# A change to a kernel

A Trainium2 kernel in Tile. Each change is traced through the code before it is run; then its result is given, and at the end why.

## The inputs

From the reference program:

~~~python
kernel_name = 'mk_sandwich_d1_jaxref_r8_a41854'
_drawn_inputs = setup_inputs
def setup_inputs(seed: int=0):
    np.random.seed(seed)
    _w = jnp.asarray
    def _L0_attn_setup():
        import jax, jax.numpy as jnp
        import numpy as np
        from jax import lax
        D_MODEL = 128
        STATE_DIM = 64
        BATCH = 4
        SEQ_LEN = 1024
        def _cayley_eigenvalues(a_params, n):
            half = n // 2
            a_full = jnp.zeros((n,), dtype=a_params.dtype)
            a_full = a_full.at[1:half + 1].set(a_params)
            a_full = a_full.at[half + 1:].set(-a_params[::-1][:n - half - 1])
            a_hat = jnp.fft.fft(a_full)
            omega = jnp.imag(a_hat)
            ones = jnp.ones_like(omega)
            num = lax.complex(ones, -omega)
            den = lax.complex(ones, omega)
            return num / den
        key = jax.random.key(seed)
        k1, k2, k3, k4 = jax.random.split(key, 4)
        u = jax.random.normal(k1, (BATCH, SEQ_LEN, D_MODEL), dtype=jnp.float32)
        a_params = jax.random.normal(k2, (STATE_DIM // 2,), dtype=jnp.float32) * 0.1
        B_w = jax.random.normal(k3, (STATE_DIM, D_MODEL), dtype=jnp.float32) / np.sqrt(D_MODEL)
        C_w = jax.random.normal(k4, (D_MODEL, STATE_DIM), dtype=jnp.float32) / np.sqrt(STATE_DIM)
        D = jnp.ones((D_MODEL,), dtype=jnp.float32)
        return {'u': u, 'a_params': a_params, 'B_w': B_w, 'C_w': C_w, 'D': D}
    _L0_attn_in = _L0_attn_setup()
    def _L0_ffn_setup():
        import jax, jax.numpy as jnp
        import numpy as np
        B, S, H = (2, 128, 128)
        E, F = (8, 512)
        GATE_TEMP = 0.1
        key = jax.random.key(seed)
        ks = jax.random.split(key, 6)
        s_h = 1.0 / np.sqrt(H)
        s_f = 1.0 / np.sqrt(F)
        return {'hidden_states': jax.random.normal(ks[0], (B, S, H), dtype=jnp.float32), 'w_router': jax.random.normal(ks[1], (H, E), dtype=jnp.float32) * s_h, 'w_gating': jax.random.normal(ks[2], (H, E), dtype=jnp.float32) * s_h, 'w_gate': jax.random.normal(ks[3], (E, H, F), dtype=jnp.float32) * s_h, 'w_up': jax.random.normal(ks[4], (E, H, F), dtype=jnp.float32) * s_h, 'w_down': jax.random.normal(ks[5], (E, F, H), dtype=jnp.float32) * s_f}
    _L0_ffn_in = _L0_ffn_setup()
    _d = {'L0_attn_u': _L0_attn_in['u'], 'L0_attn_a_params': _L0_attn_in['a_params'], 'L0_attn_B_w': _L0_attn_in['B_w'], 'L0_attn_C_w': _L0_attn_in['C_w'], 'L0_attn_D': _L0_attn_in['D'], 'L0_ffn_w_router': _L0_ffn_in['w_router'], 'L0_ffn_w_gating': _L0_ffn_in['w_gating'], 'L0_ffn_w_gate': _L0_ffn_in['w_gate'], 'L0_ffn_w_up': _L0_ffn_in['w_up'], 'L0_ffn_w_down': _L0_ffn_in['w_down']}
    _x0 = _d['L0_attn_u']
    _d['L0_attn_u'] = jax.random.normal(jax.random.fold_in(jax.random.key(seed), 1), (16, 512, 128), dtype=_x0.dtype)
    del _x0
    return _d
def setup_inputs(seed=0):
    import zlib
    import numpy as np
    out = dict(_drawn_inputs(seed))
    spreads = {'L0_attn_D': (1.0, 0.2)}
    factors = {}
    for name, (base, spread) in spreads.items():
        noise = np.random.default_rng([zlib.crc32(name.encode()), seed]).standard_normal(out[name].shape)
        drawn = base * np.exp(spread * noise) if base else spread * noise
        out[name] = jnp.asarray(drawn.astype(out[name].dtype))
    for name, factor in factors.items():
        out[name] = (out[name] * factor).astype(out[name].dtype)
    return out
~~~

## The kernel

This version passes the check below. Lines that stand in the diff are not repeated here, as marked.

~~~python
import math
from contextlib import ExitStack
import numpy as np
import concourse.bass as bass
import concourse.tile as tile
from concourse import mybir
from concourse._compat import with_exitstack
from concourse.masks import make_identity
F32 = mybir.dt.float32
F32R = mybir.dt.float32r
AF = mybir.ActivationFunctionType
ALU = mybir.AluOpType
AX = mybir.AxisListType
PSUM = bass.MemoryType.PSUM
DRAM = bass.MemoryType.DRAM
P = 128
T = 512
NT = T // P
D = 128
N = 64
E = 8
F = 512
NF = F // P
LAG = 3
LN_EPS = 1e-5
def sine_table():
    m = np.arange(N // 2)[:, None]
    j = (np.arange(2 * N) % N)[None, :]
    def sine(k):
        return np.where(k % (N // 2) == 0, 0.0, np.sin(2.0 * np.pi * (k % N) / N))
    return np.ascontiguousarray(-(sine(j * (m + 1)) + sine(j * m)).astype(np.float32))
# ... lines 32 to 42 stand in the diff
    ps_g = pool("ps_g", 2, space=PSUM)
    ps_u = pool("ps_u", 2, space=PSUM)
# ... lines 45 to 175 stand in the diff
                out=scr[:, :, q].rearrange("j k m -> k j m"),
# ... lines 177 to 318 stand in the diff
        mv, rs = ln_rstd(s6)
# ... lines 320 to 334 stand in the diff
    def up(n):
        b, e, fc = n // 32, n // 4 % 8, n % 4
# ... lines 337 to 423 stand in the diff
]
def kernel(**inputs):
    import concourse.bacc as _bacc
    from concourse.bass_utils import run_bass_kernel_spmd as _run
    nc = _bacc.Bacc("TRN2", target_bir_lowering=False, num_devices=1)
    arrays, args = {}, []
    for name in _INS + ["sines"]:
        a = np.ascontiguousarray(inputs[name]) if name in inputs else sine_table()
        arrays[f"in_{name}_dram"] = a
        args.append(
            nc.dram_tensor(f"in_{name}_dram", a.shape, mybir.dt.from_np(a.dtype), kind="ExternalInput").ap()
        )
    shape = tuple(inputs["L0_attn_u"].shape)
    args.append(nc.dram_tensor("out_0_dram", shape, F32, kind="ExternalOutput").ap())
    with tile.TileContext(nc) as tc:
        sandwich(tc, *args)
    r = _run(nc, [arrays], core_ids=[0])
    return r.results[0]["out_0_dram"]
~~~

## The check

Each version is built for the chip and then run in the instruction-level simulator with its race detector on. The run must end, and the outputs must be finite and agree with the reference within bounds. A version can fail by a data race, a semaphore race, a deadlock, NaN or inf, wrong values, a read of memory that it has not written, or a refusal by the build. The simulator fills memory that was never written with NaN and refuses most reads of bytes that still belong to an earlier tile. Tile gives a tile its slot at its first write; tiles of one tag take their slots in the order in which the code first writes them, while other ready work may be reordered; a deadlock over slots is found when the kernel is built.

## Change 1, to the kernel above

~~~diff
--- before.py
+++ after.py
@@ -32,11 +32,11 @@
 @with_exitstack
 def sandwich(ctx, tc, x, a_params, B_w, C_w, Dv, w_router, w_gating, w_gate, w_up, w_down, sines, out):
     nc = tc.nc
+    vec, act, pe, gp = nc.vector, nc.scalar, nc.tensor, nc.gpsimd
     NB = x.shape[0]
     pool = lambda name, bufs, **k: ctx.enter_context(tc.tile_pool(name=name, bufs=bufs, **k))
     const = pool("const", 1)
-    stage = pool("stage", 2)
-    fe2 = pool("fe2", 2)
+    fe = pool("fe", 1)
     small = pool("small", 3)
     hp = pool("h", 3)
     dram = pool("dram", 2, space=DRAM)
@@ -45,131 +45,147 @@
     ps_d = pool("ps_d", 2, space=PSUM)
     ps_f = pool("ps_f", 2, space=PSUM)
     ctx.enter_context(tc.manual_schedule())
+    def on_pe(b):
+        return b == 0 or b == NB - 1
     xts = {}
     def load_x(b):
-        xt = fe2.tile([P, NT, D], F32, name=f"xt{b}", tag="xt", bufs=2)
-        nc.sync.dma_start(out=xt, in_=x[b].rearrange("(c p) d -> p c d", p=P))
-        xts[b] = xt
+        xts[b] = fe.tile([P, NT, D], F32, name=f"xt{b}", tag="xt", bufs=2)
+        nc.sync.dma_start(out=xts[b], in_=x[b].rearrange("(c p) d -> p c d", p=P))
+    raw = {}
+    def load_w(e):
+        if e < 3:
+            gu = fe.tile([P, 2, T], F32, name=f"wgu{e}", tag="cwb", bufs=5)
+            ts = [gu[:, 0], gu[:, 1]]
+        else:
+            ts = [fe.tile([P, F], F32, name=f"w{k}{e}", tag="raw", bufs=4) for k in "gu"]
+        ts.append(fe.tile([P, F], F32, name=f"wd{e}", tag="raw", bufs=4))
+        nc.sync.dma_start(out=ts[0], in_=w_gate[e])
+        nc.sync.dma_start(out=ts[1], in_=w_up[e])
+        nc.sync.dma_start(
+            out=ts[2].rearrange("p (fc h) -> p fc h", fc=NF), in_=w_down[e].rearrange("(fc p) h -> p fc h", p=P)
+        )
+        raw[e] = ts
+    W = {}
+    def split_w(e, k, eng):
+        src = raw[e][k]
+        hi = const.tile([P, F], F32R, name=f"w{'gud'[k]}h{e}")
+        lo = const.tile([P, F], F32R, name=f"w{'gud'[k]}l{e}")
+        act.copy(hi, src)
+        eng.tensor_tensor(lo, src, hi.bitcast(F32), ALU.subtract)
+        W[k, e] = (hi, lo)
+    st = const.tile([N // 2, P], F32, name="st")
+    act.dma_start(out=st, in_=sines)
+    av = const.tile([N // 2, 1], F32, name="av")
+    act.dma_start(out=av, in_=a_params.unsqueeze(1))
     load_x(0)
-    st = const.tile([N // 2, P], F32, name="st")
-    nc.scalar.dma_start(out=st, in_=sines)
-    av = const.tile([N // 2, 1], F32, name="av")
-    nc.scalar.dma_start(out=av, in_=a_params.unsqueeze(1))
     bw = const.tile([P, D], F32, name="bw")
     cw2 = const.tile([D, 2, N], F32, name="cw2")
     for i in range(2):
-        nc.scalar.dma_start(out=bw[N * i : N * i + N], in_=B_w)
-        nc.scalar.dma_start(out=cw2[:, i], in_=C_w)
+        act.dma_start(out=bw[N * i : N * i + N], in_=B_w)
+        act.dma_start(out=cw2[:, i], in_=C_w)
     dbc = const.tile([P, D], F32, name="dbc")
-    nc.scalar.dma_start(out=dbc, in_=Dv.partition_broadcast(P))
+    act.dma_start(out=dbc, in_=Dv.partition_broadcast(P))
     wrg = const.tile([D, 2, E], F32, name="wrg")
-    nc.scalar.dma_start(out=wrg[:, 0], in_=w_router)
-    nc.scalar.dma_start(out=wrg[:, 1], in_=w_gating)
+    act.dma_start(out=wrg[:, 0], in_=w_router)
+    act.dma_start(out=wrg[:, 1], in_=w_gating)
+    for e in range(3):
+        load_w(e)
     ident = const.tile([P, P], F32, name="ident")
     make_identity(nc, ident)
     neghalf = const.tile([P, NT], F32, name="neghalf")
-    nc.gpsimd.memset(neghalf, -0.5)
+    gp.memset(neghalf, -0.5)
+    zero = const.tile([P, 1], F32, name="zero")
+    gp.memset(zero, 0.0)
     bases = const.tile([P, NT, 2, E], F32, name="bases")
-    nc.gpsimd.memset(bases[:, :, 0], math.e)
-    nc.gpsimd.memset(bases[:, :, 1], math.exp(10.0))
+    gp.memset(bases[:, :, 0], math.e)
+    gp.memset(bases[:, :, 1], math.exp(10.0))
     cwp = []
     for i in range(2):
         t = const.tile([P, NT, 32], F32, name=f"cwp{i}")
-        nc.gpsimd.memset(t, 0.0)
+        gp.memset(t, 0.0)
         cwp.append(t)
-    zero = const.tile([P, 1], F32, name="zero")
-    nc.gpsimd.memset(zero, 0.0)
-    raw = {}
-    def load_w(e):
-        ts = []
-        for nm, src in (("g", w_gate[e]), ("u", w_up[e])):
-            t = stage.tile([P, F], F32, name=f"w{nm}{e}", tag="raw", bufs=4)
-            nc.sync.dma_start(out=t, in_=src)
-            ts.append(t)
-        t = stage.tile([P, NF, D], F32, name=f"wd{e}", tag="raw", bufs=4)
-        nc.sync.dma_start(out=t, in_=w_down[e].rearrange("(fc p) h -> p fc h", p=P))
-        ts.append(t.rearrange("p fc h -> p (fc h)"))
-        raw[e] = ts
-    W = {}
-    def split_w(e, k):
-        nm = "gud"[k]
-        src = raw[e][k]
-        hi = const.tile([P, F], F32R, name=f"w{nm}h{e}")
-        lo = const.tile([P, F], F32R, name=f"w{nm}l{e}")
-        nc.scalar.copy(hi, src)
-        nc.gpsimd.tensor_tensor(lo, src, hi.bitcast(F32), ALU.subtract)
-        W[nm, e] = (hi, lo)
     tre = const.tile([P, T], F32, name="tre")
+    tim = fe.tile([P, T], F32, name="tim", tag="oo")
+    vec.memset(tre[:N, 0:1], 1.0)
+    vec.memset(tre[N:, 0:1], 0.0)
+    vec.memset(tim[:N, 0:1], 0.0)
+    vec.memset(tim[N:, 0:1], -1.0)
     def rotations():
-        tim = fe2.tile([P, T], F32, name="tim", tag="oo", bufs=1)
-        tmps = fe2.tile([P, T], F32, name="rtmp", tag="ob", bufs=1)
+        tmps = fe.tile([P, T], F32, name="rtmp", tag="ob")
         tmp, tm2 = tmps[:, : T // 2], tmps[:, T // 2 :]
         om = ps_f.tile([P, 1], F32, name="om", tag="f")
-        nc.tensor.matmul(om, st, av, start=True, stop=True)
-        v = nc.vector
-        nc.vector.memset(tre[:N, 0:1], 1.0)
-        nc.vector.memset(tre[N:, 0:1], 0.0)
-        nc.vector.memset(tim[:N, 0:1], 0.0)
-        nc.vector.memset(tim[N:, 0:1], -1.0)
+        pe.matmul(om, st, av, start=True, stop=True)
         oms = small.tile([P, 1], F32, name="oms", bufs=1)
-        v.tensor_copy(oms, om)
+        vec.tensor_copy(oms, om)
         den = small.tile([P, 1], F32, name="den", bufs=1)
-        v.tensor_scalar(den, oms, oms, 1.0, ALU.mult, ALU.add)
+        vec.tensor_scalar(den, oms, oms, 1.0, ALU.mult, ALU.add)
+        yield
         rd = small.tile([P, 1], F32, name="rd", bufs=1)
-        v.reciprocal(rd, den)
+        vec.reciprocal(rd, den)
+        yield
         z = small.tile([P, 2], F32, name="z0", tag="z", bufs=2)
-        v.tensor_scalar(z[:, 0:1], rd, 2.0, -1.0, ALU.mult, ALU.add)
-        v.scalar_tensor_tensor(z[:, 1:2], oms, -2.0, rd, ALU.mult, ALU.mult)
-        w = 1
+        vec.tensor_scalar(z[:, 0:1], rd, 2.0, -1.0, ALU.mult, ALU.add)
+        vec.scalar_tensor_tensor(z[:, 1:2], oms, -2.0, rd, ALU.mult, ALU.mult)
+        yield
+        w, k = 1, 0
         while w < T:
             zr, zi = z[:, 0:1], z[:, 1:2]
             last = 2 * w >= T
-            v.tensor_scalar(tmp[:, :w], tim[:, :w], zi, None, ALU.mult)
-            v.scalar_tensor_tensor(tre[:, w : 2 * w], tre[:, :w], zr, tmp[:, :w], ALU.mult, ALU.subtract)
             if not last:
-                v.tensor_scalar(tm2[:, :w], tim[:, :w], zr, None, ALU.mult)
-                v.scalar_tensor_tensor(tim[:, w : 2 * w], tre[:, :w], zi, tm2[:, :w], ALU.mult, ALU.add)
                 sq = small.tile([P, 2], F32, name="sq", bufs=2)
-                v.tensor_tensor(sq, z, z, ALU.mult)
-                zn = small.tile([P, 2], F32, name="zn", bufs=2)
-                v.tensor_tensor(zn[:, 0:1], sq[:, 0:1], sq[:, 1:2], ALU.subtract)
-                v.scalar_tensor_tensor(zn[:, 1:2], zr, 2.0, zi, ALU.mult, ALU.mult)
-                m = small.tile([P, 1], F32, name="m", bufs=2)
-                v.tensor_tensor(sq, zn, zn, ALU.mult)
-                v.tensor_tensor(m, sq[:, 0:1], sq[:, 1:2], ALU.add)
-                v.tensor_scalar(m, m, -0.5, 1.5, ALU.mult, ALU.add)
-                z = small.tile([P, 2], F32, name="z1", tag="z", bufs=2)
-                v.tensor_scalar(z, zn, m, None, ALU.mult)
-            w *= 2
+                zn = small.tile([P, 2], F32, name="zn", tag="z", bufs=2)
+                vec.tensor_tensor(sq, z, z, ALU.mult)
+                vec.scalar_tensor_tensor(zn[:, 1:2], zr, 2.0, zi, ALU.mult, ALU.mult)
+            vec.tensor_scalar(tmp[:, :w], tim[:, :w], zi, None, ALU.mult)
+            if not last:
+                vec.tensor_scalar(tm2[:, :w], tim[:, :w], zr, None, ALU.mult)
+                vec.tensor_tensor(zn[:, 0:1], sq[:, 0:1], sq[:, 1:2], ALU.subtract)
+            vec.scalar_tensor_tensor(tre[:, w : 2 * w], tre[:, :w], zr, tmp[:, :w], ALU.mult, ALU.subtract)
+            yield
+            if not last:
+                vec.scalar_tensor_tensor(tim[:, w : 2 * w], tre[:, :w], zi, tm2[:, :w], ALU.mult, ALU.add)
+                z = zn
+                if k % 3 == 2:
+                    sq = small.tile([P, 2], F32, name="sq", bufs=2)
+                    m = small.tile([P, 1], F32, name="m", bufs=1)
+                    vec.tensor_tensor(sq, z, z, ALU.mult)
+                    vec.tensor_tensor(m, sq[:, 0:1], sq[:, 1:2], ALU.add)
+                    vec.tensor_scalar(m, m, -0.5, 1.5, ALU.mult, ALU.add)
+                    z = small.tile([P, 2], F32, name="z1", tag="z", bufs=2)
+                    vec.tensor_scalar(z, zn, m, None, ALU.mult)
+                yield
+            w, k = 2 * w, k + 1
     bT = const.tile([D, P], F32, name="bT")
     cT = const.tile([P, D], F32, name="cT")
     def transposed_weights():
         pb = ps_f.tile([P, P], F32, name="pb", tag="f")
-        nc.tensor.transpose(pb, bw, ident)
-        nc.scalar.copy(bT, pb)
+        pe.transpose(pb, bw, ident)
+        act.copy(bT, pb)
         pc = ps_f.tile([P, P], F32, name="pc", tag="f")
-        nc.tensor.transpose(pc, cw2.rearrange("d i n -> d (i n)"), ident)
-        nc.scalar.copy(cT, pc)
+        pe.transpose(pc, cw2.rearrange("d i n -> d (i n)"), ident)
+        act.copy(cT, pc)
     def ln_stats(views):
         s6 = small.tile([P, NT, 6], F32, name="s6")
         for c in range(NT):
-            nc.vector.bn_stats(s6[:, c], views[c])
+            vec.bn_stats(s6[:, c], views[c])
         return s6
     def ln_rstd(s6):
         mv = small.tile([P, NT, 2], F32, name="mv")
         for c in range(NT):
-            nc.vector.bn_aggr(mv[:, c], s6[:, c])
+            vec.bn_aggr(mv[:, c], s6[:, c])
         ve = small.tile([P, NT], F32, name="ve")
-        nc.vector.tensor_scalar(ve, mv[:, :, 1], LN_EPS, None, ALU.add)
+        vec.tensor_scalar(ve, mv[:, :, 1], LN_EPS, None, ALU.add)
         rs = small.tile([P, NT], F32, name="rs")
-        nc.gpsimd.tensor_tensor(rs, ve, neghalf, ALU.pow)
+        gp.tensor_tensor(rs, ve, neghalf, ALU.pow)
         return mv, rs
     def ln_norm(outs, views, mv, rs):
         for c in range(NT):
-            nc.vector.tensor_scalar(outs[c], views[c], mv[:, c, 0:1], rs[:, c : c + 1], ALU.subtract, ALU.mult)
-    def to_features_write(src, name):
-        blk = fe2.tile([P, 4, NT, 32], F32, name=f"blk_{name}", tag="blk", bufs=1)
-        nc.vector.transpose(blk, src.rearrange("p c (j k) -> p j c k", j=4))
+            vec.tensor_scalar(outs[c], views[c], mv[:, c, 0:1], rs[:, c : c + 1], ALU.subtract, ALU.mult)
+    def tiles(t):
+        return [t[:, c] for c in range(NT)]
+    def features_write(src, name):
+        blk = fe.tile([P, 4, NT, 32], F32, name=f"blk_{name}", tag="blk")
+        vec.transpose(blk, src.rearrange("p c (j k) -> p j c k", j=4))
         scr = dram.tile([4, 32, 4, P], F32, name=f"scr_{name}", tag="scr", bufs=3)
         for q in range(4):
             nc.sync.dma_start(
@@ -177,142 +193,160 @@
                 in_=blk[32 * q : 32 * q + 32].rearrange("p j c k -> p j (c k)"),
             )
         return scr
-    def to_features_read(scr, name):
-        t = fe2.tile([D, T], F32, name=f"ft_{name}", tag="ft", bufs=1)
+    def features_read(scr, name):
+        t = fe.tile([D, T], F32, name=f"ft_{name}", tag="ft")
         nc.sync.dma_start(out=t, in_=scr.rearrange("j k q m -> (j k) (q m)"))
+        return t
+    def features_pe(src, name):
+        ps = ps_f.tile([D, T], F32, name=f"fp_{name}", tag="f")
+        for c in range(NT):
+            pe.transpose(ps[:, P * c : P * c + P], src[:, c], ident)
+        return ps
+    def features(src, name, direct):
+        if direct:
+            ps = features_pe(src, name)
+            yield
+            t = fe.tile([D, T], F32, name=f"ft_{name}", tag="ft")
+            act.copy(t, ps)
+            yield
+            return t
+        scr = features_write(src, name)
+        t = features_read(scr, name)
+        for _ in range(3):
+            yield
         return t
     blocks = {}
     def front(b):
         xt = xts[b]
-        if b + 1 < NB:
+        if 0 < b < NB - 1:
             load_x(b + 1)
-        s6 = ln_stats([xt[:, c] for c in range(NT)])
+        s6 = ln_stats(tiles(xt))
         yield
         mv, rs = ln_rstd(s6)
         yield
-        u = fe2.tile([P, NT, D], F32, name=f"u{b}", tag="u")
-        ln_norm([u[:, c] for c in range(NT)], [xt[:, c] for c in range(NT)], mv, rs)
-        yield
-        scr = to_features_write(u, f"u{b}")
-        uT = to_features_read(scr, f"u{b}")
-        du = fe2.tile([P, NT, D], F32, name=f"du{b}", tag="du", bufs=1)
-        nc.gpsimd.tensor_tensor(du, u, dbc.unsqueeze(1).broadcast_to([P, NT, D]), ALU.mult)
-        yield
-        yield
-        yield
+        u = fe.tile([P, NT, D], F32, name=f"u{b}", tag="u")
+        ln_norm(tiles(u), tiles(xt), mv, rs)
+        yield
+        du = fe.tile([P, NT, D], F32, name=f"du{b}", tag="du")
+        gp.tensor_tensor(du, u, dbc.unsqueeze(1).broadcast_to([P, NT, D]), ALU.mult)
+        uT = yield from features(u, f"u{b}", on_pe(b))
         bu = ps_f.tile([P, T], F32, name=f"bu{b}", tag="f")
-        nc.tensor.matmul(bu, bT, uT, start=True, stop=True)
-        yield
-        v = fe2.tile([P, T], F32, name=f"v{b}", tag="v", bufs=1)
-        tv = "p (c q i) -> p c q i"
-        nc.vector.tensor_tensor(
-            v.rearrange(tv, q=4, i=32),
-            bu.rearrange("p (q c i) -> p c q i", q=4, i=32),
-            tre.rearrange(tv, q=4, i=32),
-            ALU.mult,
-        )
-        yield
-        nc.vector.tensor_tensor_scan(v, v, zero.broadcast_to([P, T]), 0.0, ALU.add, ALU.add)
-        yield
-        nc.gpsimd.tensor_tensor(v, v, tre, ALU.mult)
+        pe.matmul(bu, bT, uT, start=True, stop=True)
+        yield
+        v = fe.tile([P, T], F32, name=f"v{b}", tag="v")
+        if on_pe(b):
+            vec.tensor_tensor(v, bu, tre, ALU.mult)
+        else:
+            tv = "p (c q i) -> p c q i"
+            vec.tensor_tensor(
+                v.rearrange(tv, q=4, i=32),
+                bu.rearrange("p (q c i) -> p c q i", q=4, i=32),
+                tre.rearrange(tv, q=4, i=32),
+                ALU.mult,
+            )
+        yield
+        vec.tensor_tensor_scan(v, v, zero.broadcast_to([P, T]), 0.0, ALU.add, ALU.add)
+        yield
+        (vec if b == 0 else gp).tensor_tensor(v, v, tre, ALU.mult)
         yield
         yp = ps_f.tile([P, NT, D], F32, name=f"yp{b}", tag="f")
         for c in range(NT):
-            nc.tensor.matmul(yp[:, c], v[:, P * c : P * c + P], cT, start=True, stop=True)
-        yield
-        y = du
-        nc.vector.tensor_tensor(y, yp, du, ALU.add)
-        yield
-        s6 = ln_stats([y[:, c] for c in range(NT)])
+            pe.matmul(yp[:, c], v[:, P * c : P * c + P], cT, start=True, stop=True)
+        yield
+        vec.tensor_tensor(du, yp, du, ALU.add)
+        yield
+        s6 = ln_stats(tiles(du))
         yield
         mv, rs = ln_rstd(s6)
         yield
-        yn = y
-        ln_norm([yn[:, c] for c in range(NT)], [y[:, c] for c in range(NT)], mv, rs)
-        yield
-        x2 = fe2.tile([P, NT, D], F32, name=f"x2{b}", tag="x2", bufs=2)
-        nc.gpsimd.tensor_tensor(x2, xt, yn, ALU.add)
-        yield
-        s6 = ln_stats([x2[:, c] for c in range(NT)])
+        ln_norm(tiles(du), tiles(du), mv, rs)
+        yield
+        x2 = fe.tile([P, NT, D], F32, name=f"x2{b}", tag="x2", bufs=2)
+        (vec if b == 0 else gp).tensor_tensor(x2, xt, du, ALU.add)
+        yield
+        s6 = ln_stats(tiles(x2))
         yield
         mv, rs = ln_rstd(s6)
         yield
-        xn = fe2.tile([P, NT, D], F32, name=f"xn{b}", tag="u")
-        ln_norm([xn[:, c] for c in range(NT)], [x2[:, c] for c in range(NT)], mv, rs)
-        yield
-        scr = to_features_write(xn, f"x{b}")
-        xT = to_features_read(scr, f"x{b}")
-        yield
-        yield
-        yield
-        xh = fe2.tile([D, T], F32R, name=f"xh{b}", tag="xh")
-        nc.scalar.copy(xh, xT)
-        lg = ps_f.tile([P, NT, 2, E], F32, name=f"lg{b}", tag="f")
-        for c in range(NT):
-            nc.tensor.matmul(lg[:, c], xT[:, P * c : P * c + P], wrg.rearrange("d g e -> d (g e)"), start=True, stop=True)
-        yield
-        xl = fe2.tile([D, T], F32R, name=f"xl{b}", tag="xl")
-        nc.vector.tensor_tensor(xl, xT, xh.bitcast(F32), ALU.subtract)
+        xn = fe.tile([P, NT, D], F32, name=f"xn{b}", tag="u")
+        ln_norm(tiles(xn), tiles(x2), mv, rs)
+        yield
+        xT = yield from features(xn, f"x{b}", on_pe(b))
+        xh = fe.tile([D, T], F32R, name=f"xh{b}", tag="xh", bufs=2)
+        act.copy(xh, xT)
+        yield
+        xl = fe.tile([D, T], F32R, name=f"xl{b}", tag="xl", bufs=2)
+        vec.tensor_tensor(xl, xT, xh.bitcast(F32), ALU.subtract)
+        blocks[b] = dict(xh=xh, xl=xl, x2=x2, xT=xT)
+    def route(b):
         G2 = NT * 2
-        lgv = lg.rearrange("p c g e -> p (c g) e")
-        mx = small.tile([P, G2], F32, name="mx")
-        nc.vector.tensor_reduce(mx, lgv, AX.X, ALU.max)
-        z = small.tile([P, G2, E], F32, name="lz")
-        nc.vector.tensor_tensor(z, lgv, mx.unsqueeze(2).broadcast_to([P, G2, E]), ALU.subtract)
-        ez = small.tile([P, G2, E], F32, name="ez")
-        nc.gpsimd.tensor_tensor(ez, bases.rearrange("p c g e -> p (c g) e"), z, ALU.pow)
-        yield
-        sm = small.tile([P, G2], F32, name="sm")
-        nc.vector.tensor_reduce(sm, ez, AX.X, ALU.add)
-        rc = small.tile([P, G2], F32, name="rc")
-        nc.vector.reciprocal(rc, sm)
-        pr = small.tile([P, NT, 2, E], F32, name="pr")
-        nc.vector.tensor_tensor(
-            pr.rearrange("p c g e -> p (c g) e"), ez, rc.unsqueeze(2).broadcast_to([P, G2, E]), ALU.mult
-        )
-        yield
-        cw0 = small.tile([P, NT, E], F32, name="cw0")
-        nc.vector.tensor_tensor(cw0, pr[:, :, 0], pr[:, :, 1], ALU.mult)
-        cs = small.tile([P, NT], F32, name="cs")
-        nc.vector.tensor_reduce(cs, cw0, AX.X, ALU.add)
-        nc.vector.tensor_scalar(cs, cs, 1e-9, None, ALU.add)
-        cr = small.tile([P, NT], F32, name="cr")
-        nc.vector.reciprocal(cr, cs)
+        xT = blocks[b]["xT"]
+        lg = ps_f.tile([P, G2, E], F32, name=f"lg{b}", tag="f")
+        for c in range(NT):
+            pe.matmul(
+                lg[:, 2 * c : 2 * c + 2], xT[:, P * c : P * c + P], wrg.rearrange("d g e -> d (g e)"),
+                start=True, stop=True,
+            )
+        yield
+        bc = lambda t, n: t.unsqueeze(2).broadcast_to([P, n, E])
+        mx = small.tile([P, G2], F32, name="mx", bufs=2)
+        vec.tensor_reduce(mx, lg, AX.X, ALU.max)
+        ez = small.tile([P, G2, E], F32, name="ez", bufs=2)
+        vec.tensor_tensor(ez, lg, bc(mx, G2), ALU.subtract)
+        if b == 0:
+            e4 = ez.rearrange("p (c g) e -> p c g e", g=2)
+            act.activation(e4[:, :, 0], e4[:, :, 0], AF.Exp)
+            act.activation(e4[:, :, 1], e4[:, :, 1], AF.Exp, scale=10.0)
+        else:
+            gp.tensor_tensor(ez, bases.rearrange("p c g e -> p (c g) e"), ez, ALU.pow)
+        for _ in range(1 if b == 0 else 6):
+            yield
+        sm = small.tile([P, G2], F32, name="sm", bufs=2)
+        vec.tensor_reduce(sm, ez, AX.X, ALU.add)
+        vec.reciprocal(sm, sm)
+        vec.tensor_tensor(ez, ez, bc(sm, G2), ALU.mult)
+        yield
+        pr = ez.rearrange("p (c g) e -> p c g e", g=2)
+        cw0 = small.tile([P, NT, E], F32, name="cw0", bufs=2)
+        vec.tensor_tensor(cw0, pr[:, :, 0], pr[:, :, 1], ALU.mult)
+        cs = small.tile([P, NT], F32, name="cs", bufs=2)
+        vec.tensor_reduce(cs, cw0, AX.X, ALU.add)
+        vec.tensor_scalar(cs, cs, 1e-9, None, ALU.add)
+        vec.reciprocal(cs, cs)
+        yield
         cwt = cwp[b % 2]
-        nc.vector.tensor_tensor(cwt[:, :, 0:E], cw0, cr.unsqueeze(2).broadcast_to([P, NT, E]), ALU.mult)
+        vec.tensor_tensor(cwt[:, :, 0:E], cw0, bc(cs, NT), ALU.mult)
         cwT = small.tile([P, NT, 32], F32, name="cwT", bufs=2)
-        nc.vector.transpose(cwT, cwt)
-        scw = dram.tile([32, 4, P], F32, name=f"scw{b}", tag="scw")
+        vec.transpose(cwT, cwt)
+        scw = dram.tile([E, 4, P], F32, name=f"scw{b}", tag="scw")
         for c in range(4):
             nc.sync.dma_start(
-                out=scw[0:E].rearrange("e q (c i) -> e q c i", i=32)[:, :, c], in_=cwT[32 * c : 32 * c + E]
+                out=scw.rearrange("e q (c i) -> e q c i", i=32)[:, :, c], in_=cwT[32 * c : 32 * c + E]
             )
         cwb = []
         for i in range(4):
-            t = fe2.tile([P, 2, T], F32, name=f"cwb{b}_{i}", tag="cwb", bufs=5)
+            t = fe.tile([P, 2, T], F32, name=f"cwb{b}_{i}", tag="cwb", bufs=5)
             nc.sync.dma_start(
                 out=t, in_=scw[2 * i : 2 * i + 2].rearrange("e q m -> e (q m)").partition_broadcast(P)
             )
             cwb.append(t)
-        blocks[b] = dict(xh=xh, xl=xl, cwb=cwb, x2=x2)
-        yield
+        blocks[b]["cwb"] = cwb
     def back(b, acc):
         x2 = blocks[b]["x2"]
         yield
-        ob = fe2.tile([P, 4, NT, 32], F32, name=f"ob{b}", tag="ob", bufs=1)
-        nc.vector.transpose(ob, acc.rearrange("p (q c i) -> p q c i", q=4, c=NT))
+        ob = fe.tile([P, 4, NT, 32], F32, name=f"ob{b}", tag="ob")
+        order = "p (c q i) -> p q c i" if on_pe(b) else "p (q c i) -> p q c i"
+        vec.transpose(ob, acc.rearrange(order, q=4, c=NT))
         scr = dram.tile([4, 32, 4, P], F32, name=f"sco{b}", tag="sco")
         for j in range(4):
             nc.sync.dma_start(
                 out=scr[:, :, j].rearrange("q i m -> i q m"),
                 in_=ob[32 * j : 32 * j + 32].rearrange("p q c k -> p q (c k)"),
             )
-        ot = fe2.tile([P, 4, NT, 32], F32, name=f"ot{b}", tag="ot", bufs=1)
+        ot = fe.tile([P, 4, NT, 32], F32, name=f"ot{b}", tag="ot")
         nc.sync.dma_start(out=ot.rearrange("p j c k -> p (j c k)"), in_=scr.rearrange("q i j m -> (q i) (j m)"))
-        yield
-        yield
-        yield
-        yield
+        for _ in range(4):
+            yield
         views = [ot[:, :, c] for c in range(NT)]
         s6 = ln_stats(views)
         yield
@@ -320,15 +354,36 @@
         yield
         ln_norm(views, views, mv, rs)
         yield
-        oo = fe2.tile([P, NT, D], F32, name=f"oo{b}", tag="oo", bufs=1)
+        oo = fe.tile([P, NT, D], F32, name=f"oo{b}", tag="oo")
         jk = lambda t: t.rearrange("p c (j k) -> p c j k", j=4)
-        nc.gpsimd.tensor_tensor(jk(oo), jk(x2), ot.rearrange("p j c k -> p c j k"), ALU.add)
+        gp.tensor_tensor(jk(oo), jk(x2), ot.rearrange("p j c k -> p c j k"), ALU.add)
         nc.sync.dma_start(out=out[b].rearrange("(c p) d -> p c d", p=P), in_=oo)
-        yield
-    def mm3(ps, wh, wl, mh, ml, first, last):
-        nc.tensor.matmul(ps, wh, mh, start=first, stop=False)
-        nc.tensor.matmul(ps, wl, mh, start=False, stop=False)
-        nc.tensor.matmul(ps, wh, ml, start=False, stop=last)
+    def finish(b, acc, ps, cw):
+        x2 = blocks[b]["x2"]
+        tp = ps_f.tile([P, NT, D], F32, name="tp", tag="f")
+        t = hp.tile([P, T], F32, name="ctl", tag="ct", bufs=2)
+        oo = fe.tile([P, NT, D], F32, name=f"oo{b}", tag="oo")
+        s6 = small.tile([P, NT, 6], F32, name="s6")
+        mv = small.tile([P, NT, 2], F32, name="mv")
+        rs = small.tile([P, NT], F32, name="rs")
+        for c in range(NT):
+            k = slice(P * c, P * c + P)
+            vec.tensor_tensor(t[:, k], ps[:, k], cw[:, k], ALU.mult)
+            vec.tensor_tensor(acc[:, k], acc[:, k], t[:, k], ALU.add)
+            pe.transpose(tp[:, c], acc[:, k], ident)
+        for c in range(NT):
+            vec.bn_stats(s6[:, c], tp[:, c])
+            vec.bn_aggr(mv[:, c], s6[:, c])
+            vec.tensor_scalar(mv[:, c, 1:2], mv[:, c, 1:2], LN_EPS, None, ALU.add)
+            gp.tensor_tensor(rs[:, c : c + 1], mv[:, c, 1:2], neghalf[:, 0:1], ALU.pow)
+        for c in range(NT):
+            vec.tensor_scalar(oo[:, c], tp[:, c], mv[:, c, 0:1], rs[:, c : c + 1], ALU.subtract, ALU.mult)
+            vec.tensor_tensor(oo[:, c], oo[:, c], x2[:, c], ALU.add)
+            (nc.sync if c % 2 else nc.scalar).dma_start(out=out[b, P * c : P * c + P], in_=oo[:, c])
+    def mm3(ps, w, cs, mh, ml, first, last):
+        pe.matmul(ps, w[0][:, cs], mh, start=first, stop=False)
+        pe.matmul(ps, w[1][:, cs], mh, start=False, stop=False)
+        pe.matmul(ps, w[0][:, cs], ml, start=False, stop=last)
     pend = {}
     accs = {}
     dps = {}
@@ -337,87 +392,108 @@
         B = blocks[b]
         cs = slice(128 * fc, 128 * fc + 128)
         g = ps_g.tile([P, T], F32, name=f"g{n}", tag="g")
-        mm3(g, W["g", e][0][:, cs], W["g", e][1][:, cs], B["xh"], B["xl"], True, True)
+        mm3(g, W[0, e], cs, B["xh"], B["xl"], True, True)
         u = ps_u.tile([P, T], F32, name=f"uu{n}", tag="u")
-        mm3(u, W["u", e][0][:, cs], W["u", e][1][:, cs], B["xh"], B["xl"], True, True)
+        mm3(u, W[1, e], cs, B["xh"], B["xl"], True, True)
         s = hp.tile([P, T], F32, name=f"sg{n}", tag="sg", bufs=2)
-        nc.scalar.activation(s, g, AF.Silu)
-        h = hp.tile([P, T], F32, name=f"hh{n}", tag="hh")
-        nc.vector.tensor_tensor(h, s, u, ALU.mult)
-        pend[n] = [h]
-    def split_h(n):
-        h = pend[n][0]
+        act.activation(s, g, AF.Silu)
+        pend[n] = s, u
+    def on_pool(n):
+        return n % 2 == 0 and n >= 32 and not 22 <= n % 32 < 30
+    def gate(n):
+        s, u = pend[n]
+        if on_pool(n):
+            h = hp.tile([P, T], F32, name=f"hh{n}", tag="hh", bufs=2)
+        else:
+            h = u
+        vec.tensor_tensor(h, s, u, ALU.mult)
+        pend[n] = h
+    def split_hi(n):
         hi = hp.tile([P, T], F32R, name=f"hi{n}", tag="hi", bufs=LAG + 1)
+        act.copy(hi, pend[n])
+        pend[n] = pend[n], hi
+    def split_lo(n):
+        h, hi = pend[n]
         lo = hp.tile([P, T], F32R, name=f"lo{n}", tag="lo", bufs=LAG + 1)
-        nc.scalar.copy(hi, h)
-        eng = nc.vector if n % 2 else nc.gpsimd
-        eng.tensor_tensor(lo, h, hi.bitcast(F32), ALU.subtract)
-        pend[n] = [hi, lo]
+        (gp if on_pool(n) else vec).tensor_tensor(lo, h, hi.bitcast(F32), ALU.subtract)
+        pend[n] = hi, lo
     def down(n):
         b, e, fc = n // 32, n // 4 % 8, n % 4
         if fc == 0:
             dps[b, e] = ps_d.tile([P, T], F32, name=f"d{n}", tag="d")
         cs = slice(128 * fc, 128 * fc + 128)
-        hi, lo = pend.pop(n)
-        mm3(dps[b, e], W["d", e][0][:, cs], W["d", e][1][:, cs], hi, lo, fc == 0, fc == NF - 1)
+        mm3(dps[b, e], W[2, e], cs, *pend.pop(n), fc == 0, fc == NF - 1)
     def combine(b, e):
         ps = dps.pop((b, e))
         cw = blocks[b]["cwb"][e // 2][:, e % 2]
         if e == 0:
-            accs[b] = fe2.tile([P, T], F32, name=f"acc{b}", tag="acc", bufs=1)
-            nc.vector.tensor_tensor(accs[b], ps, cw, ALU.mult)
+            accs[b] = fe.tile([P, T], F32, name=f"acc{b}", tag="acc")
+            vec.tensor_tensor(accs[b], ps, cw, ALU.mult)
+        elif b == NB - 1 and e == E - 1:
+            finish(b, accs.pop(b), ps, cw)
         else:
             t = hp.tile([P, T], F32, name=f"ct{b}_{e}", tag="ct", bufs=2)
-            nc.vector.tensor_tensor(t, ps, cw, ALU.mult)
-            nc.gpsimd.tensor_tensor(accs[b], accs[b], t, ALU.add)
-    for e in range(2):
-        load_w(e)
+            vec.tensor_tensor(t, ps, cw, ALU.mult)
+            gp.tensor_tensor(accs[b], accs[b], t, ALU.add)
+    def drive(g):
+        return next(g, 1) is not None
     transposed_weights()
-    f0 = front(0)
-    for _ in range(4):
-        next(f0)
-    rotations()
-    for i, _ in enumerate(f0):
-        if i < 3:
-            split_w(0, i)
-    load_w(2)
+    rot = rotations()
+    f = front(0)
+    splits = [(e, k) for e in range(3) for k in range(3)]
+    i = 0
+    while not drive(f):
+        i += 1
+        for _ in range(3):
+            drive(rot)
+        if i in (4, 6) or i >= 8:
+            if splits:
+                split_w(*splits.pop(0), gp)
+    for _ in rot:
+        pass
+    for s in splits:
+        split_w(*s, gp)
+    if NB > 1:
+        load_x(1)
+    load_w(3)
     total = NB * 32
     backs = []
-    f = None
-    for n in range(total + LAG + 1):
+    side = []
+    for n in range(total + LAG + 2):
         b, s = divmod(n, 32)
+        if 0 <= n - 1 < total:
+            split_hi(n - 1)
         if n < total:
             if s == 0:
-                f = front(b + 1) if b + 1 < NB else None
+                if b == 0:
+                    side.append(route(0))
+                if b + 1 < NB:
+                    f = front(b + 1)
+                    side.append(f)
             up(n)
         if 0 <= n - 1 < total:
-            split_h(n - 1)
+            split_lo(n - 1)
         m = n - LAG
         if 0 <= m < total:
             down(m)
         m -= 1
         if m >= 0 and m % 4 == 3:
             combine(m // 32, m // 4 % 8)
-            if m % 32 == 31:
-                backs.append(back(m // 32, accs.pop(m // 32)))
+            if m % 32 == 31 and m // 32 in accs:
+                side.append(back(m // 32, accs.pop(m // 32)))
+        if n < total:
+            for g in list(side):
+                if drive(g):
+                    side.remove(g)
+                    if g is f and b + 1 < NB:
+                        side.append(route(b + 1))
+            gate(n)
         if b == 0 and n < total:
-            e = n // 4 + 1
+            e = n // 4 + 3
             if e < E and n % 4 < 3:
-                split_w(e, n % 4)
-            elif n % 4 == 3 and e + 2 < E:
-                load_w(e + 2)
-        if f is not None:
-            if next(f, 1) is not None:
-                f = None
-        for g in list(backs):
-            if next(g, 1) is not None:
-                backs.remove(g)
-    for g in backs:
-        for _ in g:
-            pass
-    if f is not None:
-        for _ in f:
-            pass
+                split_w(e, n % 4, gp)
+            elif n % 4 == 3 and e + 1 < E:
+                load_w(e + 1)
 _INS = [
     "L0_attn_u", "L0_attn_a_params", "L0_attn_B_w", "L0_attn_C_w", "L0_attn_D",
     "L0_ffn_w_router", "L0_ffn_w_gating", "L0_ffn_w_gate", "L0_ffn_w_up", "L0_ffn_w_down",
~~~

### Trace

1. The hunks in order.
   - Head: engine aliases; `stage` and `fe2` merge into `fe` with default `bufs=1`.
   - Setup: `load_w` puts the gate and up weights of experts 0..2 in tag `cwb` and the rest in `raw`; `split_w` takes an engine; `tim` is allocated at top level in tag `oo`.
   - `rotations` becomes a generator with yields and normalises every third squaring.
   - `features` adds a PE transpose path for b = 0 and b = NB-1, through `ps_f`.
   - `front` loses its routing part, which becomes `route`. `back` gets an order switch, and `finish` is new.
   - `up`/`gate`/`split_hi`/`split_lo` replace `up`/`split_h`, and h may live in the `ps_u` bank.
   - The prologue loop interleaves `front(0)`, `rotations` and the weight splits. The main loop keeps a `side` list.

2. Space. Split weights: 8·3·2·2048 = 98304 bytes per partition. `fe`: xt 4096, cwb 20480, raw 8192, nine single 2048 tags (oo, ob, ft, blk, u, du, v, ot, acc) 18432, and x2/xh/xl 12288, so 63488. `hp`: sg 2, hh 2, hi 4, lo 4, ct 2 make 14·2048 = 28672. Other constants come to about 7000. The total is about 197500 plus a small pool, against roughly 208 KiB = 212992. The margin exceeds 5 KiB. PSUM pools at 2+2+2+2 fill the 8 banks.

3. Tag `cwb`, 5 slots. wgu0..2 take three and cwb0_0, cwb0_1 take the free two. cwb0_2 and cwb0_3 need wgu0 and wgu1, whose readers are all issued in the prologue (`for s in splits: split_w(*s, gp)`). For b ≥ 1, `cwb` loads are issued at n%32 = 1. The fourth new tile reuses the slot of old tile 2, whose last reader `combine(b,5)` was issued at n%32 = 27. Old tile 3 keeps the fifth slot until n%32 = 3 of the next block. No cycle.

4. Tag `raw`, 4 slots. wd0, wd1, wd2 and wg3 fill it; wu3 and wd3 need wd0 and wd1, split in the prologue. At n = 3, `load_w(4)` needs wd2, wg3 and wu3, split by n = 1. Expert 7 is split at n = 16..18 and first used at n = 28. Closed.

5. `ps_u` as h. `gate(n)` writes u in place, with one PSUM input and 4-byte output. `act.copy(hi, ...)` and the vector subtract read it at n+1, and `up(n+2)` is the next writer of that bank. The GpSimd path uses `hh` in SBUF only, so GpSimd never touches PSUM. Legal.

6. Does `front` finish before `up` needs its blocks? The non-direct `front` has 23 yields, so it ends at n%32 = 23. `route` then has 9 yields and ends on its tenth drive, at n%32 = 1 of the next block. `combine(b,0)` comes at n%32 = 7, so "cwb" exists by then.

7. The prologue, where `tre` has a new producer order. The loop is `while not drive(f)`, then `i += 1` and `for _ in range(3): drive(rot)`. No `drive(rot)` precedes it. Is all of `tre` written in program order before `front(0)` reads it?

8. Segments of `rotations`: segment 1 up to `den`, 2 is `rd`, 3 is `z`. The loop takes w = 1, 2, ..., 256, nine trips; `last` is true only at w = 256. Each of the eight other trips has two segments, so trip k starts at segment 4+2k. First trip, segment 4: `tre[:, 1:2]`. Middle trip k = 4, segment 12: `tre[:, 16:32]`. Trip k = 7 (w = 128), segment 18: `tre[:, 128:256]`. Segment 19 writes `tim[:, 128:256]`. Trip k = 8 (w = 256), segment 20: `tre[:, 256:512]`.

9. Segments of `front(0)`: 1 ln_stats; 2 ln_rstd; 3 ln_norm; 4 `du` and `features_pe`, yielding inside `features`; 5 `act.copy(t, ps)`, yielding; 6 the `bu` matmul; 7 `vec.tensor_tensor(v, bu, tre, ALU.mult)`, since `on_pe(0)` is true. `yield from` adds exactly the two yields of the direct branch.

10. Interleave: drive 1 of f, then rot 1..3 (i = 1); drive 2, then rot 4..6; drive 3, then 7..9; drive 4, then 10..12; drive 5, then 13..15; drive 6, then 16..18 (i = 6). Drive 7 of f runs now, before rot 19..21. At that point segments 1..18 have been issued, so `tre` holds columns 0..255. The multiply reads all 512.

11. Could something else have filled columns 256..511, or order the read behind the write? The only other writers of `tre` are the two memsets of column 0. `tre` is a `const` tile of its own. The segment 20 write is issued after the multiply, on the same vector engine. Dependencies follow code order, so the later write is ordered behind the read, not ahead of it. `for _ in rot: pass` comes later still. With `tc.manual_schedule()` or a reordering scheduler, the read meets bytes nobody has written. The columns are consumed, not discarded: `tensor_tensor_scan` over v follows.

12. Does a second reader matter? `(vec if b == 0 else gp).tensor_tensor(v, v, tre, ALU.mult)` is segment 9 of f, after rot 24, so it sees a full `tre`. Only the first multiply is early. Blocks 1..15 read a complete table.

13. Remaining places, briefly. `finish` reads four transposes from one `ps_f` bank only after a second loop boundary, with all PE writes issued first. `load_x(1)` comes before the main loop and `front(b)` loads b+1 for 1..14, so xt15 is present. `act.activation(..., AF.Exp)` works on SBUF in place, on non-positive inputs.

14. Weighing. Slots, banks and name order close. The one finding is certain on every schedule: `front(0)` multiplies by `tre[:, 256:512]` two rotation segments before it is written. The forecast is a read of never-written memory, met at that multiply. The NaN it would carry is a consequence that comes later.

Verdict before the run: it reads memory that it has not written, or goes out of bounds (chance of passing: 4 in 100).

### Result

The version read memory that it had not written, or went out of bounds.

~~~text
RuntimeError: Attempt to read data for sbuf tensor tre_131 (id: 25) accessed memory that's partially uninitialized
~~~

## Trying a fix

Steps 8 to 11 of the trace found this fault. The tensor `tre_131` of the message is the rotation table `tre`, and its "partially uninitialized" part is columns 256..511: segment 20 of `rotations` writes them, but only 18 segments precede the seventh drive of `front(0)`. A repair has to issue all 20 first.

~~~diff
--- before.py
+++ after.py
@@ -445,5 +445,5 @@
     while not drive(f):
         i += 1
-        for _ in range(3):
+        for _ in range(4):
             drive(rot)
         if i in (4, 6) or i >= 8:
~~~

Four rotation drives per round give 20 segments by i = 5, so `tre[:, 256:512]` is written before drive 7 of `front(0)` multiplies by it. Drives of the exhausted generator do nothing, and no tile, slot or split moves. The two `z` slots and the single `ps_f` use of `om` keep their order. What remains is a fault that this early stop hid, in `route`, the in-place PSUM gate or `finish`; recounting them shows none. Chance of passing: 88 in 100.

The patched version passed the check.

The run confirms that four drives per round put the last write of `tre` ahead of `front(0)`'s first multiply; it does not test any other hunk alone, and the patched version was not run on a chip. The patch cures the fault and keeps the generator and the change's other parts. It gives up some of the interleaving: the rotation ends one drive of `front(0)` before the multiply.

## Why change 1 failed

The deciding rule comes from the check as stated: memory never written must as a rule not be read. The starting kernel was protected because it ran `rotations()` whole, after four steps of `f0` and before the remaining steps that read the table. Nothing beyond the drive counts enforces the order now.

On a chip (not run) harm follows from the code: half of block 0's multiply would use whatever SBUF held, and the scan carries it on.

The trace in hindsight. The forecast was right. Steps 8 to 10 decided it by counting both generators, and step 11 closed the remaining way out, since the only other writers are memsets of column 0. Step 3 is wrong in one number, which does not bear on the result: it puts the `cwb` loads at n%32 = 1 for every b ≥ 1, but block NB-1 takes the direct path, whose `front` has 21 yields, so its loads are issued at n%32 = 31 of the block before. The slots still close there, since `combine(b,5)` was issued at n%32 = 27. Step 3 also quotes a line that issues nothing: the loop over `drive(f)` has issued all nine splits by i = 14, so `for s in splits` finds an empty list. Its claim that the readers are issued in the prologue holds. The message confirms the tile but does not name the reader. The patched version, which differs only in the count per drive, supports step 12 that the later readers were sound, and the closings on space, slot order and `ps_u` reuse.

To carry over. When a producer called whole becomes a generator interleaved with its consumer, count the segments of both and check, for each read of the consumer, that every segment writing bytes which that read covers is issued before it.
